# A change to a kernel

A Trainium2 kernel in raw Bass. Each change is traced through the code before it is run; then its result is given, and at the end why.

## The inputs

From the reference program:

~~~python
kernel_name = 'mk_gnn_preln_d4_gnn_r32_3cae65'
~~~

The reference program's inputs, by name, type and shape:

~~~text
x: float32 [3125, 128]
src: int32 [50000]
dst: int32 [50000]
edge_attr_64: float32 [50000, 64]
edge_weight: float32 [50000]
L0_gnn_fc_w: float32 [128, 128]
L0_gnn_fc_b: float32 [128]
L0_gnn_conv_w: float32 [2, 128, 128]
L0_gnn_conv_b: float32 [2, 128]
L0_gnn_bn_gamma: float32 [3, 128]
L0_gnn_bn_beta: float32 [3, 128]
L1_gnn_W_node: float32 [128, 128]
L1_gnn_W_edge: float32 [128, 64]
L1_gnn_a: float32 [4, 96]
L2_gnn_Wq: float32 [128, 128]
L2_gnn_bq: float32 [128]
L2_gnn_Wk: float32 [128, 128]
L2_gnn_bk: float32 [128]
L2_gnn_Wv: float32 [128, 128]
L2_gnn_bv: float32 [128]
L2_gnn_Wo: float32 [128, 128]
L2_gnn_bo: float32 [128]
L3_gnn_Wt: float32 [2, 128, 128]
L3_gnn_bt: float32 [2, 128]
L3_gnn_Wg: float32 [2, 128]
L3_gnn_bg: float32 [2]
~~~

## The kernel

This version passes the check below. Parts that the changes do not touch are left out, as marked.

~~~python
import concourse.bass as bass
from concourse import mybir
from contextlib import ExitStack
F32 = mybir.dt.float32
BF16 = mybir.dt.bfloat16
I32 = mybir.dt.int32
U32 = mybir.dt.uint32
U8 = mybir.dt.uint8
ALU = mybir.AluOpType
ACT = mybir.ActivationFunctionType
AX = mybir.AxisListType.X
P = 128
D = 128
# ... lines 14 to 65 left out
def parts_before(k):
    return groups_before(min(k, 4), ("sum",)) + (PACKS + 1) * max(k - 4, 0)
# ... lines 68 to 111 left out
def there(g, before=GROUPS):
    return not isinstance(g, int) or 0 <= g < before
def gnn_kernel(nc, x, src, dst, edge_attr, edge_weight, fc_w, fc_b, conv_w, conv_b, bn_gamma, bn_beta,
               W_node, W_edge, a_vec, Wq, bq, Wk, bk, Wv, bv, Wo, bo, Wt, bt, Wg, bg, out):
    ctx = ExitStack()
    with ctx:
# ... lines 118 to 136 left out
        HN = sb("HN", [P, NB, D])
# ... lines 138 to 143 left out
        ZT = big[:, 0:NP]
# ... lines 145 to 147 left out
        ACC = sb("ACC", [P, NB * AW])
        acc3 = ACC[:, :].rearrange("p (b f) -> p b f", b=NB)
# ... lines 150 to 158 left out
        dinv_out = sb("dinv_out", [P, NB])
# ... lines 160 to 172 left out
        cols = sb("cols", [P, 14])
# ... lines 174 to 178 left out
        S = arena[:, 3 * NB * D + NB * 8:3 * NB * D + NB * 8 + TILES * H]
# ... lines 180 to 234 left out
        last = sb("last", [P, TILES])
# ... lines 236 to 314 left out
        psum = ctx.enter_context(nc.psum_tensor("psum", [P, 4096], F32))
        bank = [psum[:, 512 * i:512 * (i + 1)] for i in range(8)]
# ... lines 317 to 378 left out
        s_gate_in = sem("s_gate_in")
        s_gate_out = sem("s_gate_out")
        s_back = sem("s_back")
        s_taken = sem("s_taken")
# ... lines 383 to 391 left out
        s_weighted = sem("s_weighted")
# ... lines 393 to 410 left out
        s_part = sem("s_part")
# ... lines 412 to 453 left out
        s_dve = sem("s_dve")
# ... lines 455 to 465 left out
        T_CH = [(c, min(4, NB - 4 * c)) for c in range((NB + 3) // 4)]
# ... lines 467 to 469 left out
        SUMS = {1: 0, 2: 1, 7: 2}
# ... lines 471 to 474 left out
        def back_bank(stage, c):
            return bank[(3, 4)[c % 2] if stage == 7 else 6 + before(stage, c, MADE) % 2]
        def side_bank(stage, c):
            return bank[(5, 6)[c % 2] if stage == 7 else 2 + before(stage, c, SIDE) % 2]
        def sums_of(k, c, n):
            if k in IN_PSUM:
                return bank[c][:, 0:n * P].rearrange("p (b f) -> p b f", b=n)
            return acc3[:, 4 * c:4 * c + n, 0:D]
        MADE = {0: 0, 1: 1, 2: 2, 3: 3, 5: 4, 6: 5, 7: 6}
        SIDE = {3: 0, 6: 1, 7: 2}
        CHUNKS = len(T_CH)
        def flow(*lanes):
            for slot in range(CHUNKS + max(lag for lag, _ in lanes)):
                for lag, work in lanes:
                    if 0 <= slot - lag < CHUNKS:
                        work(*T_CH[slot - lag])
        def before(stage, c, table):
            return CHUNKS * table[stage] + c
        @block.sync
        def _(sp):
# ... lines 495 to 512 left out
            for k, v in enumerate([fc_b, conv_b[0], conv_b[1], bn_gamma[0], bn_gamma[1], bn_gamma[2],
                                   bn_beta[0], bn_beta[1], bn_beta[2]]):
                sp.dma_start(cols[:, k:k + 1], v.rearrange("(p o) -> p o", o=1)).then_inc(s_load_w, 16)
            for k, v in enumerate([bo, bt[0], bt[1], Wg[0], Wg[1]]):
                sp.dma_start(cols[:, 9 + k:10 + k], v.rearrange("(p o) -> p o", o=1)).then_inc(s_load_w, 16)
# ... lines 518 to 522 left out
            def store(to, of, landed, c, n):
                if n == 4:
                    sp.dma_start(to[c * 4 * P:(c + 1) * 4 * P, :].rearrange("(b p) f -> p b f", p=P), of[:, 4 * c:4 * c + 4, :]).then_inc(landed, 16)
                else:
                    sp.dma_start(to[c * 4 * P:N, :], of[0:TAIL, 4 * c, :]).then_inc(landed, 16)
            assert T_CH[-1] == (CHUNKS - 1, 1)
# ... lines 529 to 533 left out
            for a, of in enumerate((later_block, blk_i[0:1, :])):
                sp.dma_start(where_dram.rearrange("o (n a w) -> o n a w", a=2, w=G)[:, :, a, :],
                             of.rearrange("o (n w) -> o n w", w=G)).then_inc(s_itemrow, 16)
# ... lines 537 to 544 left out
            for k in range(1, 4):
                for c, n in T_CH:
                    if k == 3:
                        sp.wait_ge(s_kv, 2 * c + (n + 1) // 2)
                    else:
                        sp.wait_ge(s_table, CHUNKS * (k if k < 3 else k - 1) + c + 1)
# ... lines 551 to 571 left out
            sp.wait_ge(s_turned, CHUNKS * TURNED[5] + 1)
# ... lines 573 to 578 left out
            for c, n in T_CH:
                sp.wait_ge(s_table, CHUNKS * (len(PASSES) - 1) + c + 1)
                store(out, X, s_out, c, n)
            sp.wait_ge(s_out, 16 * CHUNKS)
            for k in range(4):
                sp.wait_ge(s_stored[k], 16 * CHUNKS)
        @block.gpsimd
        def _(pool):
# ... lines 587 to 606 left out
            for k in range(4):
                pool.wait_ge(s_stored[k], 16 * CHUNKS)
                pool.wait_ge(s_idx, 1 if k == 0 else 3)
                idx = idx_u if k == 0 else idx_s
                for g in range(GROUPS):
# ... lines 612 to 617 left out
                    elif k in IN_PSUM:
                        to, landed = rows8[g % LONG], s_slot[g % LONG]
                        if g >= LONG:
                            pool.wait_ge(s_part, groups_before(k, ("sum",)) + g - LONG + 1)
                    else:
                        to, landed = rows[:, g % RING], s_rows[g % RING]
                        if g >= RING:
                            pool.wait_ge(s_part, g - RING + 1)
# ... lines 626 to 630 left out
        def _(act):
            done = [0]
# ... lines 633 to 636 left out
            def link(ins):
                done[0] += 1
                ins.then_inc(s_act, 1)
                act.wait_ge(s_act, done[0])
            def positive(c, n):
# ... lines 642 to 644 left out
            def spread_degrees(which, to):
                if which == 0:
                    act.wait_ge(s_degT, 1)
                    nc.scalar.activation(degrees[:, :, :].rearrange("p a n -> p (a n)"), bank[0][0:NB, 0:2 * P], ACT.Copy).then_inc(s_deg, 1)
                for c, n in T_CH:
                    act.wait_ge(s_spread, CHUNKS * which + c + 1)
                    nc.scalar.activation(to[:, c * 512:c * 512 + n * P], bank[c % 2][:, 0:n * P], ACT.Copy).then_inc(s_spreadc, 1)
            def turned(stage, func=ACT.Copy):
                def work(c, n):
                    g = before(stage, c, TURNED)
                    act.wait_ge(s_turned, g + 1)
                    nc.scalar.activation(FT[:, c * 512:c * 512 + n * P], bank[g % 2][:, 0:n * P], func).then_inc(s_ft, 1)
                return work
            def made(stage, bias=None):
                def work(c, n):
                    g = before(stage, c, MADE)
                    act.wait_ge(s_made, g + 1)
                    to, of = ZT[:, c * 512:c * 512 + n * P], made_bank(stage, c)[:, 0:n * P]
                    if bias is None:
                        nc.scalar.activation(to, of, ACT.Copy).then_inc(s_zt, 1)
# ... lines 665 to 670 stand in the diff
                    act.wait_ge(s_side, g + 1)
                    nc.scalar.activation(stat[:, 6, 4 * c:4 * c + n], side_bank(stage, c)[:, 0:n], ACT.Tanh,
                                         bias=bgb[:, stage - 6:stage - 5]).then_inc(s_side_read, 1)
                return work
            def only(chunk, work):
                return lambda c, n: work() if c == chunk else None
            act.wait_ge(s_uemm, 1)
            act.wait_ge(s_consts, 1)
            link(nc.scalar.activation(ue2[0:64, 0:4], bank[7][0:64, 0:4], ACT.Copy))
            link(nc.scalar.activation(ue2[64:128, 4:8], bank[7][64:128, 0:4], ACT.Copy))
            act.sem_inc(s_ue, 1)
            act.wait_ge(s_recbase, 1)
            def edge_scores(g, half):
                act.wait_ge(s_es, g + 1)
                act.sem_inc(s_gate, 1)
                nc.scalar.activation(rec[:, bass.ds(G * g, G), R_E:R_E + 4],
                                     bank[2 + half][0:LANES, 0:32].rearrange("p (c h) -> p c h", h=4), ACT.Copy).then_inc(s_esc, 1)
            def edge_features(i):
                buf = i % 2
                for half in range(2):
# ... lines 691 to 696 left out
                    nc.scalar.activation(eaT[:, half, :], bank[half][:, 0:4 * LANES], ACT.Copy).then_inc(s_eaTc, 1)
                    if g >= 1:
                        edge_scores(g - 1, 1 - half)
            def pair_counts(c):
                n = min(2, BATCHES - c)
                act.wait_ge(s_both, c + n)
                of = psum[:, 512 * (4 + c % 4):512 * (4 + c % 4 + n)].rearrange("p (g k) -> p g k", k=P)
                for j in range(4):
                    lo, hi = KEYS * j, KEYS * (j + 1)
                    nc.scalar.activation(upto[lo:hi, :, 4 * c:4 * (c + n)].rearrange("p s g -> p g s"), of[lo:hi, :, lo:lo + NB],
                                         ACT.Copy).then_inc(s_upto, 1)
            def turned_keys(b):
# ... lines 709 to 711 left out
                nc.scalar.activation(ohdF[b % 2], bank[4][:, 0:4 * LANES], ACT.Copy).then_inc(s_ohTc, 1)
# ... lines 713 to 724 left out
            def sort_records():
                def keep(g, half):
                    act.wait_ge(s_sorted, g + 1)
                    act.sem_inc(s_gate, 1)
                    nc.scalar.activation(recS[:, bass.ds(G * g, G), :],
                                         bank[2][:, 0:G * REC].rearrange("p (t r) -> p t r", r=REC), ACT.Copy).then_inc(s_perm, 1)
                for i in steps(act, PAIRS):
                    for half in range(2):
# ... lines 733 to 738 left out
                        for j in range(G):
                            nc.scalar.activation(signs[:, half, j, :], bank[j // 4][:, (j % 4) * P:(j % 4 + 1) * P], ACT.Sign,
                                                 scale=-1.0, bias=key[:, bass.ds(G * g + j, 1)],
# ... lines 742 to 747 left out
            def item_tables():
                for c in range(4):
# ... lines 750 to 752 left out
                    nc.scalar.activation(turned_fields[0:CHUNK_T, c].rearrange("p a e -> p (a e)"), bank[7][0:CHUNK_T, 0:3 * P], ACT.Copy).then_inc(s_itemc, 1)
                for w in range(2):
                    for e in range(2):
                        act.wait_ge(s_itemp, P_FIELDS + 2 * w + e + 1)
                        lo, hi = 512 * w, min(512 * (w + 1), FIRSTS)
                        nc.scalar.activation(ends[e][:, lo:hi], bank[7][:, 0:hi - lo], ACT.Copy).then_inc(s_itemc, 1)
            def item_counts():
                def keep(b, slot, i, peeled):
                    for part in range(2):
# ... lines 762 to 764 left out
                        nc.scalar.activation(packed[slot][:, 512 * part:512 * (part + 1)], bank[7][:, :], ACT.Copy).then_inc(s_itemc, 1)
# ... lines 766 to 780 left out
            def part_pass(k):
# ... lines 782 to 785 left out
                def transposed(g, half, slot, loads):
# ... lines 787 to 791 left out
                    nc.scalar.activation(o, dstb[:, slot, :, :].rearrange("p t n -> p (t n)"), ACT.Square,
                                         scale=-1.0, bias=lane[:, 0:1]).then_inc(s_sq, 1)
                    act.wait_ge(s_sq, n0 + g + 1)
                    nc.scalar.activation(o, o, ACT.Relu, scale=-1.0, bias=ones[:, 0:1]).then_inc(s_oht, 1)
                def run_edges(p, which):
                    if p0 or there(p - 2):
                        act.wait_ge(s_full, p0 + p - 1)
                    nc.scalar.activation(rst2[:, which, :], etab[:, bass.ds(p, 1), :].rearrange("p a e -> p (a e)"), ACT.Copy).then_inc(s_rst, 1)
                def block_edges(p, which):
                    if p0 or there(p - 2):
                        act.wait_ge(s_farg, p0 + p - 1)
                    nc.scalar.activation(newblk[:, which, 0:SLOTS * heads].rearrange("p (h t) -> p h t", t=SLOTS),
                                         mreset[:, bass.ds(SLOTS * p, SLOTS)].unsqueeze(1).to_broadcast([P, heads, SLOTS]), ACT.Copy).then_inc(s_newb, 1)
                def onehots(g, half):
# ... lines 806 to 808 left out
                    for j in range(G):
                        one = recS[:, bass.ds(G * g + j, 1), :].rearrange("p t r -> p (t r)")
                        nc.scalar.activation(OHF[:, half, j, :], iota[:, 0:P], ACT.Square, scale=-1.0,
# ... lines 812 to 814 left out
                    nc.scalar.activation(o, o, ACT.Relu, scale=-1.0, bias=ones[:, 0:1]).then_inc(s_ohf, 1)
                def exponents(p):
# ... lines 817 to 822 left out
                    for half in range(2):
# ... lines 824 to 828 left out
                        if k == 3:
                            nc.scalar.activation(to[:, :, sw + heads], last[:, bass.ds(2 * G * p + G * half, G)], ACT.Copy, scale=BIG).then_inc(s_mx, 1)
                        nc.scalar.activation(to[:, :, sw:sw + heads], lm16[:, G * half:G * half + G, 0:heads], ACT.Copy).then_inc(s_mx, 1)
                def leave(p, which, half):
# ... lines 833 to 836 left out
                    for c in range(3):
                        n = min(3, G - 3 * c)
                        nc.scalar.activation(sums[k][:, which, G * half + 3 * c:G * half + 3 * c + n, :],
                                             bank[c][:, 0:n * WW[k]].rearrange("p (t f) -> p t f", t=n), ACT.Copy).then_inc(s_sums, 1)
# ... lines 841 to 883 left out
                if k == 2:
                    act.wait_ge(s_kept, PAIRS)
                    for b0 in range(0, NB, G):
                        n = min(G, NB - b0)
                        _, lasts = nc.values_load_multi_w_load_instructions(
                            tlast_i[0:1, b0:b0 + n], engines=[act.engine], min_val=0, max_val=(PAIRS - 1) * 4 * SLOTS + SLOTS - 1,
                            skip_runtime_bounds_check_because="a block's last tile has a row of the table")
                        for j in range(n):
                            nc.scalar.activation(m3[:, b0 + j, 0:4],
                                                 rtab[:, bass.ds(lasts[j], 4 * SLOTS)].rearrange("p (h t) -> p h t", t=SLOTS)[:, :, 0],
                                                 ACT.Copy).then_inc(s_mall, 1)
            for c, n in enumerate([4, 3]):
                act.wait_ge(s_wt, c + 1)
                nc.scalar.activation(wT[:, 4 * c:4 * c + n, :].rearrange("p b f -> p (b f)"), bank[c][:, 0:n * P], ACT.Copy).then_inc(s_wtc, 1)
            root(); root()
            for layer in range(3):
                if layer == 0:
                    root()
                    flow((0, turned(0, ACT.Relu)), (1, only(0, root)), (1, made(0, cols[:, 0:1])))
                else:
# ... lines 904 to 906 left out
                    flow((0, made(layer, cols[:, layer:layer + 1])))
                answer(bnv[:, 3:4], bnv[:, 2:3], ACT.Sqrt)
                act.wait_ge(s_bnv, layer + 1)
                for c, n in T_CH:
                    to = HT if layer == 0 else FT
                    nc.scalar.activation(to[:, c * 512:c * 512 + n * P], ZT[:, c * 512:c * 512 + n * P], ACT.Relu,
                                         scale=bnv[:, 5:6], bias=bnv[:, 6:7]).then_inc(s_relu, 1)
                if layer == 0:
                    spread_degrees(0, hn1)
                    sort_records()
            root()
            flow((0, turned(3, ACT.Relu)), (1, only(0, root)), (1, made(3)))
            part_pass(2)
            answer(stat[:, 4:8, :].rearrange("p h b -> p b h"), m3[:, :, 0:4], ACT.Exp, scale=-1.0)
            root()
            flow((0, turned(4, ACT.Relu)), (1, only(0, root)))
            part_pass(3)
# ... lines 924 to 930 stand in the diff
                def work(c, n):
                    g = before(stage, c, TURNED)
                    if stage in LNS:
                        pe.wait_ge(s_normed, NB * LNS[stage] + 4 * c + n)
                    else:
                        pe.wait_ge(s_divided, c + 1)
                    if g >= 2:
                        pe.wait_ge(s_ft, g - 1)
                    for q in range(n):
                        last = nc.tensor.transpose(bank[g % 2][:, q * P:(q + 1) * P], HN[:, 4 * c + q, :], ident[:, :])
                    last.then_inc(s_turned, 1)
                return work
            def make(stage, w):
                def work(c, n):
                    g = before(stage, c, MADE)
                    if stage in (1, 2):
                        pe.wait_ge(s_weighted, before(stage, c, SUMS) + 1)
                    elif stage == 7:
                        pe.wait_ge(s_sum_in, c + 1)
                    else:
                        pe.wait_ge(s_ft, before(stage, c, TURNED) + 1)
                    if g >= 2:
                        pe.wait_ge(s_zt, g - 1)
                    nc.tensor.matmul(made_bank(stage, c)[:, 0:n * P], w, FT[:, c * 512:c * 512 + n * P], start=True, stop=True).then_inc(s_made, 1)
                return work
            def side(stage, of, column, width):
                def work(c, n):
                    g = before(stage, c, SIDE)
                    if stage == 3:
                        pe.wait_ge(s_ft, before(stage, c, TURNED) + 1)
                    else:
                        pe.wait_ge(s_zt, before(stage, c, MADE) + 1)
                    if g >= 2:
                        pe.wait_ge(s_side_read, g - 1)
                    if stage == 7 and c < 2:
                        pe.wait_ge(s_weighted, before(stage, 0, SUMS) + 6 + c)
                    for q in range(n):
                        last = nc.tensor.matmul(side_bank(stage, c)[:, q * width:(q + 1) * width], of[:, (4 * c + q) * P:(4 * c + q + 1) * P], column,
                                                start=True, stop=True)
                    last.then_inc(s_side, 1)
                return work
            def back(stage):
                def work(c, n):
                    g = before(stage, c, MADE)
                    if stage == 0:
                        pe.wait_ge(s_relu, c + 1)
                    elif stage < 3:
                        pe.wait_ge(s_hadd, CHUNKS * (stage - 1) + c + 1)
                    else:
# ... lines 980 to 985 stand in the diff
                    for q in range(n):
                        last = nc.tensor.transpose(back_bank(stage, c)[:, q * P:(q + 1) * P], of[:, (4 * c + q) * P:(4 * c + q + 1) * P], ident[:, :])
                    last.then_inc(s_back, 1)
                return work
            def degree_rows():
                pe.wait_ge(s_dinv, 1)
                nc.tensor.transpose(bank[0][0:NB, 0:P], dinv_in[:, :], ident[:, :])
                nc.tensor.transpose(bank[0][0:NB, P:2 * P], dinv_out[:, :], ident[:, :]).then_inc(s_degT, 1)
                pe.wait_ge(s_deg, 1)
            def spread_degrees(which):
                if which:
                    pe.wait_ge(s_sums, 3 * groups_before(len(PASSES), ("part",)))
                for c, n in T_CH:
                    g = CHUNKS * which + c
                    if c >= 2:
                        pe.wait_ge(s_spreadc, g - 1)
                    for q in range(n):
                        last = nc.tensor.matmul(bank[c % 2][:, q * P:(q + 1) * P], ident[0:NB, 4 * c + q:4 * c + q + 1].to_broadcast([NB, P]),
                                                degrees[:, which, :], start=True, stop=True)
                    last.then_inc(s_spread, 1)
                pe.wait_ge(s_spreadc, CHUNKS * (which + 1))
            def products(c, n):
                pe.wait_ge(s_ft, before(4, c, TURNED) + 1)
# ... lines 1009 to 1017 left out
            def queries():
                pe.wait_ge(s_kv, 2 * CHUNKS - 1)
# ... lines 1020 to 1054 left out
            def keys_across(n):
                if n >= 2:
                    pe.wait_ge(s_later, 4 * (n - 1))
                for j in range(4):
                    last = nc.tensor.matmul(bank[5 + 2 * (n % 2)][0:LANES, j * LANES:(j + 1) * LANES],
                                            e_key[:, 4 * n + j:4 * n + j + 1].to_broadcast([LANES, LANES]), ident[0:LANES, 0:LANES], start=True, stop=True)
# ... lines 1061 to 1114 left out
            for a, to in enumerate((bank[5][:, 0:TILES], bank[7][0:1, 0:TILES])):
                for i in range(7):
                    weights = weigh2[:, i, 0:1].to_broadcast([P, P]) if a == 0 else weigh2[:, i, 1:2]
# ... lines 1118 to 1149 left out
            def block_regs(g):
                _, vals = nc.values_load_multi_w_load_instructions(
                    blk_i[0:1, bass.ds(G * g, G)], engines=[pe.engine], min_val=0, max_val=NB - 1,
                    skip_runtime_bounds_check_because="the table holds min(count of blocks, NB - 1)")
# ... lines 1154 to 1173 left out
            def sum_pass(k):
                if k in IN_PSUM:
                    return long_pass(k)
                for i in steps(pe, ITERS):
                    for q in range(RING):
# ... lines 1179 to 1186 left out
                        last.then_inc(s_part, 1)
# ... lines 1188 to 1212 left out
                        last = nc.tensor.matmul(bank[7][:, 0:hi - lo], onesw[0:1, :], behind_row[:, lo:hi], start=False, stop=True)
                    last.then_inc(s_itemp, 1)
            def pack_items(b, slot, part):
                if part == 0:
                    pe.wait_ge(s_itemv, V_TILES + 2 * b + 2)
                pe.wait_ge(s_itemc, C_PICKS + 2 * b + part)
                for j in range(4):
                    lo, hi = P * (4 * part + j), P * (4 * part + j + 1)
                    last = nc.tensor.matmul(bank[7][:, P * j:P * (j + 1)], onehots[slot][0][:, lo:hi], onehots[slot][1][:, lo:hi],
                                            start=True, stop=True)
                last.then_inc(s_itemp, 1)
            def clear_sums(k):
                pe.wait_ge(s_free, {1: 1, 4: 2, 5: 3}[k])
                for c, n in T_CH:
                    nc.tensor.matmul(bank[c][:, 0:n * P], zero[0:1, 0:P], zero[0:1, 0:n * P], start=True, stop=False)
            def close_sums():
                for c, _ in T_CH:
                    last = nc.tensor.matmul(bank[c][:, 0:1], zero[0:1, 0:P], zero[0:1, 0:1], start=False, stop=True)
                return last
            def long_pass(k):
                edge_columns()
                clear_sums(k)
                for g, slot, i in eights(pe, 2):
                    vals = block_regs(g)
                    pe.wait_ge(s_ohw, G * (GROUPS + g + 1))
# ... lines 1238 to 1248 left out
                    last.then_inc(s_part, 1)
# ... lines 1250 to 1261 left out
            def turn_sums(c, n):
                pe.wait_ge(s_weighted, before(7, c, SUMS) + 1)
                if c >= 2:
                    pe.wait_ge(s_nodes, c - 1)
                for q in range(n):
                    last = nc.tensor.transpose(bank[(7, 0)[c % 2]][:, q * P:(q + 1) * P], acc3[:, 4 * c + q, 0:D], ident[:, :])
                last.then_inc(s_itemp, 1)
            def item_regs(q, half):
                _, vals = nc.values_load_multi_w_load_instructions(
                    where[0:1, G * (2 * q + half):G * (2 * q + half + 1)], engines=[pe.engine], min_val=0, max_val=NB - 1,
                    skip_runtime_bounds_check_because="the table holds block numbers of at most NB - 1")
# ... lines 1273 to 1275 left out
            def block_pass(k):
# ... lines 1277 to 1280 left out
                pe.wait_ge(s_table, CHUNKS * k)
                ahead = []
                for m, b in bites(k):
                    vals = ahead if b >= firsts else None
                    pe.wait_ge(s_cast, m + 1)
                    for j in range(PACK):
# ... lines 1287 to 1292 left out
                        elif j == 0 or w < NB * NB:
                            d, of = min(w, NB * NB - 1) // NB, min(w, NB * NB - 1) % NB
                            for part in (table[:, of * AW:of * AW + D], rest[:, of * D:(of + 1) * D], tail[:, of * D:(of + 1) * D]):
                                last = nc.tensor.matmul(psum[:, d * P:(d + 1) * P], item, high(part), start=False, stop=False)
                    last.then_inc(s_part, 1)
# ... lines 1298 to 1301 left out
                close_sums().then_inc(s_part, 1)
# ... lines 1303 to 1368 left out
            for layer in range(3):
                if layer == 0:
                    flow((0, turn(0)), (1, make(0, wfc[:, 0, :])))
                else:
                    flow((0, make(layer, wfc[:, layer, :])))
                flow((0, back(layer)))
# ... lines 1375 to 1379 left out
            flow((0, turn(3)), (1, make(3, wT[:, 0, :])), (1, side(3, FT, ust[:, :], 8)), (2, back(3)))
            pe.wait_ge(s_feat, 1)
            part_pass(2)
            flow((0, turn(4)), (1, products))
            queries()
            pe.wait_ge(s_q, CHUNKS)
            part_pass(3)
            flow((0, turn(5)), (1, make(5, wT[:, 4, :])), (2, back(5)))
# ... lines 1388 to 1392 left out
        def _(dve):
            done = [0]
            asked = [0]
            v = nc.vector
            def link(ins):
                done[0] += 1
                ins.then_inc(s_dve, 1)
                dve.wait_ge(s_dve, done[0])
            def queued(ins):
                done[0] += 1
                ins.then_inc(s_dve, 1)
# ... lines 1404 to 1423 left out
            for c in range(BATCHES):
                for of, to in ((e_blk, ohd), (e_sblk, ohs)):
                    v.tensor_tensor(to[:, BATCH * c:BATCH * (c + 1), :], iota[0:LANES, 0:KEYS].unsqueeze(1).to_broadcast([LANES, BATCH, KEYS]),
                                    of[:, BATCH * c:BATCH * (c + 1)].unsqueeze(2).to_broadcast([LANES, BATCH, KEYS]), ALU.is_equal).then_inc(s_keys, 1)
# ... lines 1428 to 1479 left out
            for b in range(BATCHES):
                if b >= 2:
                    dve.wait_ge(s_look, b - 1)
                v.tensor_tensor(counted[b % 2], upto[:, :, 4 * b:4 * b + 4].rearrange("p s q -> p q s").unsqueeze(2).to_broadcast([P, 4, 4, NB]),
                                quarter.unsqueeze(1).unsqueeze(3).to_broadcast([P, 4, 4, NB]), ALU.mult).then_inc(s_base, 1)
# ... lines 1485 to 1510 left out
            link(v.tensor_scalar(lane_diag[:, :, :], ident[:, :].unsqueeze(1).to_broadcast([P, 4, P]), lane[:, 0:1], None, ALU.mult))
# ... lines 1512 to 1553 left out
            for i in range(7):
                queued(v.tensor_scalar(begun[:, i, :], tile_start, quart[:, 0, i:i + 1], None, ALU.is_gt))
            for i in range(7):
                dve.wait_ge(s_dve, done[0] - 6)
                queued(v.scalar_tensor_tensor(within_tile[:, i, :], tile_start, quart[:, 1, i:i + 1], begun[:, i, :], ALU.is_lt, ALU.mult))
            dve.wait_ge(s_dve, done[0])
# ... lines 1560 to 1566 left out
            for i in rounds(dve, COLS // G // 10):
                for r in range(5):
                    if there(i - 1):
                        dve.wait_ge(s_hmm, 5 * i + r - 4)
                    for both in range(2):
                        g = 10 * i + 2 * r + both
                        for kind, (blk, loc) in enumerate(((e_blk[:, :], rec[:, :, R_DST]), (e_sblk[:, :], e_sloc[:, :]))):
                            buf = 4 * r + 2 * both + kind
                            v.tensor_tensor(ohlo[buf], counting.unsqueeze(1).to_broadcast([LANES, G, P]),
                                            loc[:, bass.ds(G * g, G)].unsqueeze(2).to_broadcast([LANES, G, P]), ALU.is_equal).then_inc(s_hoh, 1)
                            v.tensor_tensor(ohhi[buf], counting[:, 0:NB].unsqueeze(1).to_broadcast([LANES, G, NB]),
                                            blk[:, bass.ds(G * g, G)].unsqueeze(2).to_broadcast([LANES, G, NB]), ALU.is_equal).then_inc(s_hoh, 1)
# ... lines 1579 to 1588 left out
            link(v.reciprocal(dinv_out[:, :], stat[:, 3, :]))
            dve.sem_inc(s_dinv, 1)
            def per_node(s):
                return s.unsqueeze(2).to_broadcast([P, NB, D])
            ft3 = FT[:, :].rearrange("p (b f) -> p b f", b=NB)
            def norm_stats(c, n, half=HALF):
                for b in range(4 * c, 4 * c + n):
                    queued(v.bn_stats(lnst[:, b, :], X[:, b, :]))
                dve.wait_ge(s_dve, done[0])
                for b in range(4 * c, 4 * c + n):
                    queued(v.bn_aggr(meanvar[:, b, :], lnst[:, b, :]))
                if c + 1 == half:
                    norm_ask(0, 4 * half)
                elif c + 1 == CHUNKS:
# ... lines 1603 to 1605 left out
                elif c + 1 == CHUNKS:
                    norm_answer(4 * half, NB)
            def norm_ask(lo, hi):
                dve.wait_ge(s_dve, done[0])
# ... lines 1610 to 1612 left out
            def norm_answer(lo, hi):
                dve.wait_ge(s_sq_out, asked[0])
                link(v.reciprocal(stat[:, 4, lo:hi], stat[:, 3, lo:hi]))
                for b in range(lo, hi):
                    v.tensor_scalar(HN[:, b, :], X[:, b, :], meanvar[:, b, 0:1], stat[:, 4, b:b + 1], ALU.subtract, ALU.mult).then_inc(s_normed, 1)
            def chunk_of(t, c, n):
                return t[:, 4 * c:4 * c + n, :]
            def turned_back(stage, c, n):
                g = before(stage, c, MADE)
                dve.wait_ge(s_back, g + 1)
                return back_bank(stage, c)[:, 0:n * P].rearrange("p (b f) -> p b f", b=n)
            def add_to_x(stage):
                def work(c, n):
                    of = turned_back(stage, c, n)
                    v.tensor_tensor(chunk_of(X, c, n), chunk_of(X, c, n), of, ALU.add).then_inc(s_taken, 1)
                    dve.wait_ge(s_taken, before(stage, c, MADE) + 1)
                    norm_stats(c, n)
                return work
            def feature_chunk(t, c, n):
                return t[:, c * 512:c * 512 + n * P].rearrange("p (b f) -> p b f", b=n)
            def weighted_nodes(layer, c, n):
                if 4 * P * (c + 1) > NP - TILES * REC // 2:
                    dve.wait_ge(s_sorted, GROUPS)
                v.tensor_tensor(feature_chunk(FT, c, n), sums_of(layer - 1, c, n), chunk_of(HN, c, n), ALU.mult).then_inc(s_weighted, 1)
# ... lines 1637 to 1640 left out
            def table_by_degree(stage):
                def work(c, n):
                    of = turned_back(stage, c, n)
                    v.tensor_tensor(TAB[:, 4 * c:4 * c + n, 0:D], of, dinv_in[:, 4 * c:4 * c + n].unsqueeze(2).to_broadcast([P, n, D]),
                                    ALU.mult).then_inc(s_taken, 1)
                    dve.wait_ge(s_taken, before(stage, c, MADE) + 1)
                    dve.sem_inc(s_table, 1)
                return work
            def residual(layer):
                def work(c, n):
                    dve.wait_ge(s_relu, CHUNKS * layer + c + 1)
                    h = HT[:, c * 512:c * 512 + n * P]
                    v.tensor_tensor(h, h, FT[:, c * 512:c * 512 + n * P], ALU.add).then_inc(s_hadd, 1)
                return work
            def head_table(c, n):
                of = turned_back(3, c, n)
                g = before(3, c, SIDE)
                v.tensor_copy(TAB[:, 4 * c:4 * c + n, 0:D], of).then_inc(s_taken, 1)
                dve.wait_ge(s_side, g + 1)
                scores = bank[2 + g % 2][:, 0:8 * n].rearrange("p (b f) -> p b f", b=n)
                queued(v.tensor_copy(chunk_of(at4, c, n), scores[:, :, 4:8]))
                v.tensor_copy(TAB[:, 4 * c:4 * c + n, D:D + 4], scores[:, :, 0:4]).then_inc(s_side_read, 1)
                dve.wait_ge(s_taken, before(3, c, MADE) + 1)
                dve.wait_ge(s_side_read, g + 1)
                dve.wait_ge(s_dve, done[0])
                dve.sem_inc(s_table, 1)
            def gated_table(stage):
# ... lines 1668 to 1680 stand in the diff
                    whole = TAB[:, 4 * c:4 * c + n, 0:D]
                    link(v.tensor_tensor(feature_chunk(rest, c, n), whole, high(whole), ALU.subtract))
                    link(v.tensor_tensor(feature_chunk(tail, c, n), feature_chunk(rest, c, n), high(feature_chunk(rest, c, n)), ALU.subtract))
# ... lines 1684 to 1692 stand in the diff
                    return v.tensor_tensor(chunk_of(HN, c, n).rearrange("p b (h d) -> p b h d", h=heads), total[:, 4 * c:4 * c + n, :, 0:w],
                                           total[:, 4 * c:4 * c + n, :, w].unsqueeze(3).to_broadcast([P, n, heads, w]), ALU.mult)
                return work
            def compare(to, k, g):
                return v.tensor_tensor(to, (iota[:, 0:P] if k in HEADS else iota_p).unsqueeze(1).to_broadcast([P, G, P]),
                                       records(k)[:, bass.ds(G * g, G), R_DST].unsqueeze(2).to_broadcast([P, G, P]), ALU.is_equal)
            def block_regs(g, n=G):
                _, vals = nc.values_load_multi_w_load_instructions(
                    blk_i[0:1, bass.ds(G * g, n)], engines=[dve.engine], min_val=0, max_val=NB - 1,
                    skip_runtime_bounds_check_because="the table holds min(count of blocks, NB - 1)")
# ... lines 1703 to 1708 left out
            def diagonals(g, half):
                if there(g - 2):
                    dve.wait_ge(s_keyb, g - 1)
                v.tensor_tensor(dgb[:, half, :, :], ident_p.unsqueeze(1).to_broadcast([P, G, P]),
                                recU[:, bass.ds(G * g, G), R_DST].unsqueeze(2).to_broadcast([P, G, P]), ALU.mult).then_inc(s_dg, 1)
            def permutations(g, half):
# ... lines 1715 to 1717 left out
                v.tensor_tensor(permb[:, half, :, :], iota2_p.unsqueeze(1).to_broadcast([P, G, P]),
                                sgnsum[:, half, :].unsqueeze(2).to_broadcast([P, G, P]), ALU.is_equal).then_inc(s_rk, 1)
            def edge_start():
                link(v.tensor_copy(dcol, recS[:, :, R_DST]))
                dve.sem_inc(s_dcol, 1)
                queued(v.memset(last[:, :], 1.0))
                queued(v.memset(etab[:, :, :], -BIG))
                link(v.tensor_copy(spread.rearrange("p (t h) -> p t h", h=H), ident[:, :].unsqueeze(2).to_broadcast([P, P, H])))
            def edge_columns():
                dve.wait_ge(s_dT, 1)
                rest = TILES - 3 * P
                queued(v.tensor_scalar(dT[:, 0:3 * P], bank[7][:, 0:3 * P], BIG, None, ALU.mult))
                queued(v.tensor_scalar(dT[0:rest, 3 * P:4 * P], bank[7][0:rest, 3 * P:4 * P], BIG, None, ALU.mult))
                queued(v.tensor_copy(dTb[:, 0:3, :].rearrange("p c e -> p (c e)"), bank[7][:, 0:3 * P]))
                queued(v.tensor_copy(dTb[0:rest, 3, :], bank[7][0:rest, 3 * P:4 * P]))
                queued(v.memset(steps_[:, :, 0:1], -BIG))
                dve.wait_ge(s_dve, done[0])
                dve.sem_inc(s_dTr, 1)
                queued(v.tensor_tensor(steps_[:, 0:3, 1:P], dT4[:, 0:3, 0:P - 1], dT4[:, 0:3, 1:P], ALU.subtract))
                queued(v.tensor_tensor(steps_[0:rest, 3, 1:P], dT4[0:rest, 3, 0:P - 1], dT4[0:rest, 3, 1:P], ALU.subtract))
# ... lines 1738 to 1770 left out
            def long_pass(k):
                parts = groups_before(k, ("sum",))
                def prepare(g, slot):
                    if there(g - LONG):
                        dve.wait_ge(s_part, parts + g - LONG + 1)
# ... lines 1776 to 1779 left out
                dve.wait_ge(s_dve, done[0])
# ... lines 1781 to 1807 left out
                dve.wait_ge(s_part, parts + GROUPS)
            def block_pass(k):
                parts = parts_before(k)
                dve.wait_ge(s_dve, done[0])
                dve.sem_inc(s_free, 1)
                for m, b in bites(k):
                    dve.wait_ge(s_bite[m // 2 % 4], bite_loads(m))
                    if m >= HELD:
                        dve.wait_ge(s_part, parts + m - PACKS * (k - 4) - HELD + (1 if m - PACKS * (k - 4) >= HELD else 0))
                    v.tensor_copy((bite16 if b < FIRSTS // PACK else bite32)[m % HELD], bite8[m % LONG]).then_inc(s_cast, 1)
                dve.wait_ge(s_part, parts + PACKS + 1)
            def sum_pass(k, weighted):
                if k in IN_PSUM:
                    return long_pass(k)
                def prepare(g, q):
                    if there(g - RING):
                        dve.wait_ge(s_part, g - RING + 1)
# ... lines 1825 to 1834 left out
                queued(v.tensor_copy(iota_p, iota[:, 0:P]))
                queued(v.tensor_copy(iota2_p, iota2))
                queued(v.tensor_copy(ident_p, ident[:, :]))
# ... lines 1838 to 1841 left out
                dve.wait_ge(s_stored[0], 16 * CHUNKS)
                diagonals(0, 0)
                for i in rounds(dve, ITERS):
                    for q in range(RING):
# ... lines 1846 to 1853 left out
                        dve.wait_ge(s_part, g + 1)
# ... lines 1855 to 1864 left out
            def part_pass(k):
# ... lines 1866 to 1928 left out
                def weigh(p, half, slot):
# ... lines 1930 to 1935 left out
                    v.tensor_tensor(heads_of(weighed[k][:, half, :, :], k)[:, :, :, 0:w], part.rearrange("p t (h d) -> p t h d", h=heads),
                                    ex.unsqueeze(3).to_broadcast([P, G, heads, w]), ALU.mult).then_inc(s_msg, 1)
# ... lines 1938 to 1978 left out
                def rescale(p, which, first):
# ... lines 1980 to 1987 left out
                    v.tensor_tensor(heads_of(own, k), heads_of(own, k),
                                    f[:, 1:SLOTS, :].unsqueeze(3).to_broadcast([P, 2 * G, heads, w + 1]), ALU.mult).then_inc(s_scale, 1)
# ... lines 1990 to 2121 left out
                if k == 2:
                    dve.wait_ge(s_mall, NB)
                    link(v.tensor_scalar(stat[:, 0, :], hist[:, 0, :], 1.0, None, ALU.min))
                    link(v.tensor_tensor(m3[:, :, 0:4], m3[:, :, 0:4], stat[:, 0, :].unsqueeze(2).to_broadcast([P, NB, 4]), ALU.mult))
# ... lines 2126 to 2132 left out
            flow((0, norm_stats))
            for layer in range(3):
                def channel_stats(c, n):
                    dve.wait_ge(s_zt, before(layer, c, MADE) + 1)
                    queued(v.bn_stats(bnst[:, c, :], ZT[:, c * 512:min(N, c * 512 + 512)]))
                if layer == 0:
                    flow((0, channel_stats))
                else:
                    dve.wait_ge(s_spreadc, CHUNKS)
                    flow((0, lambda c, n: weighted_nodes(layer, c, n)), (2, lambda c, n: sorted_rows() if layer == 1 and c == 2 else None), (3, channel_stats))
                dve.wait_ge(s_dve, done[0])
# ... lines 2144 to 2147 left out
                link(v.tensor_tensor(bnv[:, 5:6], bnv[:, 4:5], cols[:, 3 + layer:4 + layer], ALU.mult))
                link(v.tensor_tensor(bnv[:, 7:8], bnv[:, 0:1], bnv[:, 5:6], ALU.mult))
                link(v.tensor_tensor(bnv[:, 6:7], cols[:, 6 + layer:7 + layer], bnv[:, 7:8], ALU.subtract))
                dve.sem_inc(s_bnv, 1)
                if layer == 0:
                    flow((0, table_by_degree(0)))
                elif layer == 1:
                    flow((0, residual(1)), (2, table_by_degree(1)))
                else:
                    flow((0, residual(2)), (2, add_to_x(2)))
                if layer < 2:
                    sum_pass(layer, True)
            flow((0, head_table))
# ... lines 2161 to 2164 left out
            link(v.tensor_tensor(stat[:, 4:8, :], stat[:, 4:8, :], stat[:, 0, :].unsqueeze(1).to_broadcast([P, 4, NB]), ALU.mult))
# ... lines 2166 to 2168 left out
            def add_divided(c, n):
                link(divided(c, n))
                link(v.tensor_tensor(chunk_of(X, c, n), chunk_of(X, c, n), chunk_of(HN, c, n), ALU.add))
                norm_stats(c, n, 2)
            flow((0, add_divided))
            for c, n in T_CH:
                for h in range(0, n, 2):
                    r, m = 2 * c + h // 2, min(2, n - h)
                    dve.wait_ge(s_qkv, r + 1)
                    v.tensor_tensor(QKV[:, 4 * c + h:4 * c + h + m, D:3 * D], bank[4 + r % 4][:, 0:2 * D * m].rearrange("p (b f) -> p b f", b=m),
                                    bqkv[:, 1:3, :].rearrange("p a f -> p (a f)").unsqueeze(1).to_broadcast([P, m, 2 * D]), ALU.add).then_inc(s_kv, 1)
            for c, n in T_CH:
                dve.wait_ge(s_qkv, 2 * CHUNKS - 1 + c + 1)
                v.scalar_tensor_tensor(chunk_of(HN, c, n), bank[4 + c % 4][:, 0:n * D].rearrange("p (b f) -> p b f", b=n), 0.25,
                                       bqkv[:, 0, :].unsqueeze(1).to_broadcast([P, n, D]), ALU.mult, ALU.add).then_inc(s_q, 1)
            total = part_pass(3)
            link(v.tensor_scalar(total[:, :, :, 16], total[:, :, :, 16], 1.0e-30, None, ALU.max))
            link(v.reciprocal(total[:, :, :, 16], total[:, :, :, 16]))
            divided = heads_divided(total, 8)
# ... lines 2188 to 2201 stand in the diff
                link(v.scalar_tensor_tensor(chunk_of(X, c, n), chunk_of(HN, c, n), 0.0, chunk_of(X, c, n), ALU.max, ALU.add))
                dve.sem_inc(s_table, 1)
            flow((0, result))
_INS = ['x', 'src', 'dst', 'edge_attr_64', 'edge_weight', 'L0_gnn_fc_w', 'L0_gnn_fc_b', 'L0_gnn_conv_w', 'L0_gnn_conv_b',
        'L0_gnn_bn_gamma', 'L0_gnn_bn_beta', 'L1_gnn_W_node', 'L1_gnn_W_edge', 'L1_gnn_a', 'L2_gnn_Wq', 'L2_gnn_bq',
        'L2_gnn_Wk', 'L2_gnn_bk', 'L2_gnn_Wv', 'L2_gnn_bv', 'L2_gnn_Wo', 'L2_gnn_bo', 'L3_gnn_Wt', 'L3_gnn_bt',
        'L3_gnn_Wg', 'L3_gnn_bg']
def kernel(**inputs):
    import numpy as _np
    import concourse.bacc as _bacc
# ... lines 2212 to 2223 left out
~~~

## The check

Each version is built for the chip and then run in the instruction-level simulator with its race detector on. The run must end, and the outputs must be finite and agree with the reference within bounds. A version can fail by a data race, a semaphore race, a deadlock, NaN or inf, wrong values, a read of memory that it has not written, or a refusal by the build. The simulator fills memory that was never written with NaN and refuses most reads of bytes that still belong to an earlier tile. The race detector takes semaphore waits and drains, with what follows from them, as order. Queue order serves between TensorE's matmuls and transposes, except in the row-tile case below; on another engine it does not order a compute instruction's write after an earlier compute instruction's read, whatever the distance. It also counts as data races, when nothing orders them, two engines on one PSUM bank and 32-partition quadrant, reads included; two matmuls from different row tiles of one tiling mode into one bank and quadrant; and two Pool instructions in which different Q7 cores both read or both write the same 16 partitions, the cores being counted from each operand's start partition. A wait on an engine's compute instruction covers its earlier compute instructions. Most reads of SBUF or PSUM bytes last written under another tensor's name are refused, padding included.

## Change 1, to the kernel above

~~~diff
--- before.py
+++ after.py
@@ -665,6 +665,19 @@
                     else:
                         nc.scalar.activation(to, of, ACT.Identity, bias=bias).then_inc(s_zt, 1)
                 return work
+            def scaled_sums(k):
+                def work(c, n):
+                    if c == 0:
+                        act.wait_ge(s_part, parts_before(k + 1))
+                    for q in range(n):
+                        last = nc.scalar.activation(acc3[:, 4 * c + q, 0:D], sums_of(k, c, n)[:, q, :], ACT.Copy,
+                                                    scale=dinv_out[:, 4 * c + q:4 * c + q + 1])
+                    last.then_inc(s_weighted, 1)
+                return work
+            def kept_nodes(c, n):
+                act.wait_ge(s_back, before(7, c, MADE) + 1)
+                nc.scalar.activation(HN[:, 4 * c:4 * c + n, :], back_bank(7, c)[:, 0:n * P].rearrange("p (b f) -> p b f", b=n),
+                                     ACT.Copy).then_inc(s_gate_in, 1)
             def gates(stage):
                 def work(c, n):
                     g = before(stage, c, SIDE)
@@ -924,7 +937,8 @@
             flow((0, turned(5)), (1, made(5, cols[:, 9:10])))
             root()
             flow((0, turned(6, ACT.Relu)), (1, only(0, root)), (1, made(6, cols[:, 10:11])), (2, gates(6)))
-            flow((0, positive), (2, made(7, cols[:, 11:12])), (3, gates(7)))
+            flow((0, scaled_sums(4)), (2, positive), (4, made(7, cols[:, 11:12])), (5, gates(7)), (6, kept_nodes))
+            flow((0, scaled_sums(5)))
         @block.tensor
         def _(pe):
             def turn(stage):
@@ -980,6 +994,8 @@
                         pe.wait_ge(s_zt, g + 1)
                     if g >= 2:
                         pe.wait_ge(s_taken, g - 1)
+                    if stage == 7 and c >= 2:
+                        pe.wait_ge(s_gate_in, c - 1)
                     if stage == 7 and c < 2:
                         pe.wait_ge(s_weighted, before(stage, 0, SUMS) + 4 + c)
                     of = HT if stage < 3 else ZT
@@ -1668,13 +1684,9 @@
                 def work(c, n):
                     of = turned_back(stage, c, n)
                     g = before(stage, c, SIDE)
-                    if stage == 7:
-                        v.tensor_copy(chunk_of(HN, c, n), of).then_inc(s_gate_in, 1)
                     dve.wait_ge(s_side_read, g + 1)
                     v.tensor_tensor(stat[:, 7, 4 * c:4 * c + n], stat[:, 6, 4 * c:4 * c + n], dinv_out[:, 4 * c:4 * c + n], ALU.mult).then_inc(s_gate_out, 1)
                     dve.wait_ge(s_gate_out, g - CHUNKS + 1)
-                    if stage == 7:
-                        dve.wait_ge(s_gate_in, c + 1)
                     v.tensor_tensor(TAB[:, 4 * c:4 * c + n, 0:D], of, stat[:, 7, 4 * c:4 * c + n].unsqueeze(2).to_broadcast([P, n, D]),
                                     ALU.mult).then_inc(s_taken, 1)
                     dve.wait_ge(s_taken, before(stage, c, MADE) + 1)
@@ -1684,9 +1696,9 @@
                     dve.sem_inc(s_table, 1)
                 return work
             def with_neighbours(c, n):
-                for b in range(4 * c, 4 * c + n):
-                    queued(v.scalar_tensor_tensor(HN[:, b, :], sums_of(5, c, n)[:, b - 4 * c, :], dinv_out[:, b:b + 1], HN[:, b, :], ALU.mult, ALU.add))
-                dve.wait_ge(s_dve, done[0])
+                dve.wait_ge(s_gate_in, c + 1)
+                dve.wait_ge(s_weighted, before(7, 0, SUMS) + CHUNKS + c + 1)
+                link(v.tensor_tensor(chunk_of(HN, c, n), acc3[:, 4 * c:4 * c + n, 0:D], chunk_of(HN, c, n), ALU.add))
             def heads_divided(total, heads):
                 w = D // heads
                 def work(c, n):
@@ -2188,14 +2200,11 @@
             flow((0, lambda c, n: divided(c, n).then_inc(s_divided, 1)), (3, add_to_x(5)))
             flow((0, gated_table(6)))
             block_pass(4)
-            def next_sums(c, n):
-                v.tensor_tensor(acc3[:, 4 * c:4 * c + n, 0:D], sums_of(4, c, n), dinv_out[:, 4 * c:4 * c + n].unsqueeze(2).to_broadcast([P, n, D]),
-                                ALU.mult).then_inc(s_weighted, 1)
             def next_nodes(c, n):
                 dve.wait_ge(s_itemp, P_PICKS + 2 * PACKS + c + 1)
                 v.tensor_tensor(feature_chunk(FT, c, n), bank[(7, 0)[c % 2]][:, 0:n * P].rearrange("p (b f) -> p b f", b=n),
                                 feature_chunk(ZT, c, n), ALU.add).then_inc(s_nodes, 1)
-            flow((0, next_sums), (3, next_nodes), (7, gated_table(7)))
+            flow((0, next_nodes), (4, gated_table(7)))
             block_pass(5)
             def result(c, n):
                 with_neighbours(c, n)
~~~

### Trace

1. Hunks in diff order.
 - ACT gains `scaled_sums(k)`: reads `bank[c]` through `sums_of`, writes `acc3`, waits `s_part`, increments `s_weighted`. It also gains `kept_nodes`: waits `s_back`, reads `back_bank(7, c)` (bank 3 or 4), writes `HN`, increments `s_gate_in`.
 - ACT's stage 7 flow becomes lanes 0, 2, 4, 5, 6, followed by `flow((0, scaled_sums(5)))`.
 - PE `back`: stage 7 with c >= 2 also waits `s_gate_in` for c - 1.
 - DVE `gated_table`: the copy into `HN` and its wait go.
 - DVE `with_neighbours`: waits `s_gate_in` and `s_weighted`, then adds `acc3` to `HN`.
 - DVE: `next_sums` goes; the flow becomes `(0, next_nodes), (4, gated_table(7))`.

2. Sizes. `side` at stage 7, c = 1 waits for `s_weighted` at `before(7,0,SUMS) + 7`. The sums occupy banks 0 to CHUNKS-1, and `turn_sums` uses banks 7 and 0. This fits CHUNKS = 7, with sums in banks 0 to 6 and NB = 25. `before(7,0,SUMS)` is 14.

3. `scaled_sums(4)`, start. ACT at c = 0 waits `s_part` for `parts_before(5)`, which is `parts_before(4) + PACKS + 1`. That is the value DVE awaits at the end of `block_pass(4)`, raised by `close_sums().then_inc(s_part, 1)`. All accumulation into banks 0 to 6 is therefore over before the first read. An activation from PSUM to SBUF with a `[P,1]` SBUF `scale` is legal, both being F32 as far as the printed lines show. `dinv_out` was written long before by a linked reciprocal.

4. Do two engines incrementing `s_weighted` make a semaphore race? DVE gives 1 to 14 in layers 1 and 2. PE's `make(1)` and `make(2)` wait for all 14 before the later parts that ACT waits on. ACT's increments 15 to 21 follow those. Pass 5's 22 to 28 come from ACT alone. This question closes on `pe.wait_ge(s_weighted, before(stage, c, SUMS) + 1)`.

5. Do the freed banks still have cover? `back` c = 0 writes bank 3 after 18, meaning chunk 3 has been read; c = 1 writes bank 4 after 19. `side` takes banks 5 and 6 after 20 and 21. `turn_sums(1)` writes bank 0 after 16. The stage 7 `made_bank` line is left out; elimination suggests banks 1 and 2. `make(7)` waits `s_sum_in`. `positive(0)` sits in ACT slot 2 after `scaled_sums` 0 to 2, so a wait on it would cover the reads of banks 0 to 2. The increment itself is in left-out lines.

6. Could the new slots deadlock? ACT slot 4 runs scaled(4), positive(2), made(0); slot 5 runs scaled(5), positive(3), made(1), gates(0); slot 6 runs scaled(6), positive(4), made(2), gates(1), kept(0). `side(0)` needs count 20 from slot 5, which needs made(0) and positive(2); PE's `side(0)` already needs `s_zt`, which lay behind positive(2) before as well. `side(1)` needs 21, the first item of slot 6, behind gates(0) and positive(3), both available. `back(2)` needs kept(0), behind made(2), gates(1) and positive(4). The old order also put made(2) behind positive(4). DVE keeps the distance of 4 between `next_nodes` and `gated_table`. PE's lags for stage 7 are left out, so this is only consistent, not proven; no cycle appears in the printed lines.

7. Who reads bank 3 at stage 7, chunk 0? PE writes it in `back(0)` and raises `s_back`. DVE then runs
 `v.tensor_tensor(TAB[:, 4 * c:4 * c + n, 0:D], of, stat[:, 7, ...]` with `of` in `bank[3]`. ACT runs `kept_nodes(0)`, whose source is also `back_bank(7, 0)` = `bank[3]`. Both span all 128 partitions. Before the change DVE did both reads, so no pair of engines met on the bank. Does anything order them now?
 - ACT's own wait is `act.wait_ge(s_back, before(7, c, MADE) + 1)`, which holds for both readers alike.
 - DVE waits `s_back`, then `s_side_read` for g + 1, from ACT's gates(0). That is in slot 5; kept(0) is in slot 6, after it. The wait covers gates(0) and earlier, not kept(0).
 - From DVE to ACT, the order would need ACT to see `s_taken` or something after it. Before kept(0), ACT waits through positive(4) on DVE's `next_nodes(4)`. In DVE slot 4 that comes before gated(0), since the lane order is `next_nodes`, then `gated_table`. It does not cover gated(0)'s read.
 - made(2) and gates(1) depend on PE's make(2) and side(1). Neither waits for `s_taken` of stage 7 chunk 0; only `back(2)` does, and made(2) and gates(1) do not need it.
 - The removed `dve.wait_ge(s_gate_in, c + 1)` was the one wait that could have put DVE behind kept(c).
 So the two reads of bank 3 are unordered. The Trainium skill's PSUM page says that two different engines on one bank and quadrant at once raise `PSUM_COLLISION`, with ScalarE read against VectorE read included.

8. Middle trip, c = 3: bank 4. gated(3) waits gates(3); kept(3) in ACT slot 9 follows gates(3). By then positive has ended at chunk 6, so even less of DVE's progress is awaited. `back(5)` waits both `s_taken` for chunk 3 and `s_gate_in` 4, which protects the overwrite but does not separate the readers. Last trip, c = 6, bank 3: the same pair, unordered.

9. A second place: `clear_sums(5)` writes banks 0 to 6 after `pe.wait_ge(s_free, 3)`. DVE raises it in `block_pass(5)` after waiting its own `s_dve`. `back(6)` waits `s_gate_in` 5, covering kept(4) at most. kept(5) reads bank 4 and kept(6) reads bank 3; DVE first waits `s_gate_in` in `with_neighbours`, after pass 5. Nothing printed puts the clearing matmuls behind these reads. The lines 1277 to 1280 are left out; this is a further likely race, met later.

10. `with_neighbours`: the add waits `s_gate_in` for c + 1 and `s_weighted` for 14 + 7 + c + 1, so both inputs have landed. `scaled_sums(5)` overwrites `acc3` after `s_part` reaches `parts_before(6)`; PE's `turn_sums` reads precede that increment in its queue. The arithmetic agrees with the old form: sum times `dinv_out`, plus `HN`.

11. Weighing. Values, counts and operands look right, and no cycle is visible. The fault met first is the unordered pair of `kept_nodes` and `gated_table(7)` on banks 3 and 4, present from chunk 0 on every schedule, as no wait separates them. The clearing of banks 3 and 4 in pass 5 would be a second race. The forecast is a data race reported as two engines on one PSUM bank.

Verdict before the run: it fails with a data race (chance of passing: 4 in 100).

### Result

The version failed with a data race.

~~~text
PsumBankConflict: PSUM bank conflict (core 0): DVE READ(psum) and the earlier Activation READ(psum) both use PSUM bank 3, partitions 0-31, and nothing orders them: the earlier instruction is Activation instruction #3066 and engine DVE is only synchronized with Activation instructions through #3062.
Prior Instruction I-12017 : ACT Activation wait:S[s_back]>=43 out=[dt.float32@HN_set:[[3200, 128], [1, 512]]] in=[dt.float32@psum_set+1536:[[4096, 128], [1, 512]], 0, 1, 0] func=ActivationFunctionType.Copy  update:S[s_gate_in]++1
Current Instruction I-58063 : DVE TensorTensor wait:S[s_gate_out]>=8 out=[dt.float32@arena_set+6400:[[16456, 128], [136, 4], [1, 128]]] in=[dt.float32@psum_set+1536:[[4096, 128], [1, 512]], dt.float32@stat_set+175:[[200, 128], [1, 4], [0, 128]]] op=AluOpType.mult  update:S[s_taken]++1
~~~

## Trying a fix

Step 7 names this pair: Activation #3066 is `kept_nodes(0)`, waiting `s_back` 43; the DVE multiply waiting `s_gate_out` 8 is `gated_table(7)`, chunk 0. Both read bank 3, and DVE knows Activation only through #3062. Restoring the deleted `s_gate_in` wait also covers step 9's clearing.

~~~diff
--- before.py
+++ after.py
@@ -1688,4 +1688,6 @@
                     v.tensor_tensor(stat[:, 7, 4 * c:4 * c + n], stat[:, 6, 4 * c:4 * c + n], dinv_out[:, 4 * c:4 * c + n], ALU.mult).then_inc(s_gate_out, 1)
                     dve.wait_ge(s_gate_out, g - CHUNKS + 1)
+                    if stage == 7:
+                        dve.wait_ge(s_gate_in, c + 1)
                     v.tensor_tensor(TAB[:, 4 * c:4 * c + n, 0:D], of, stat[:, 7, 4 * c:4 * c + n].unsqueeze(2).to_broadcast([P, n, D]),
                                     ALU.mult).then_inc(s_taken, 1)
~~~

Each stage 7 multiply now follows `kept_nodes` of its chunk, and `s_free` for pass 5 follows all seven copies. `kept_nodes(c)` lies behind `positive(c + 4)`, likely fed by `next_nodes(c + 4)`, which DVE issues before `gated_table(7)` of chunk c. `back(c + 2)` already waited for both readers. The left-out tensor lags still leave a deadlock possible, and later lines may hide another race, but passing is more likely. Chance of passing: 83 in 100.

The patched version passed the check.

The pass confirms for the simulator that the wait orders bank 3's and bank 4's two readers and builds without deadlock; the patched version was not run on a chip. The patch cures the fault. It gives up any start of a stage 7 table multiplication before its chunk's copy, but keeps the moved copy and scaling. Clearing for pass 5 is covered through `s_free`, which no run tested alone. The wait on `s_gate_in` in `with_neighbours` is now redundant.

## Why change 1 failed

The rule comes from the message and the Trainium skill's PSUM page: two engines on one PSUM bank and 32-partition quadrant must be ordered, reads included.

Before the change DVE made both reads itself; the change moved one to Activation and deleted the wait on `s_gate_in` that would have ordered the two.

A chip would be harmed whenever the reads overlap: the page reports status 1004 and mostly wrong data.

The trace in hindsight. The forecast of the failure was right, and step 7 decided it.

The counts hold: 14 for `before(7, 0, SUMS)`, bank 4 at c = 3, and `s_gate_in` 5 at `back(6)`. NB = 25 is confirmed by the message's row of 3200.

Steps 5, 6 and 7 rested partly on left-out lines for `positive`, `made_bank` and the tensor engine's stage 7 lags, and step 9 on those of `block_pass`.

Step 9's second fault, `clear_sums(5)` against `kept_nodes(5)` and `kept_nodes(6)`, was not run to a message. The pass of the patched version settles the deadlock doubt of step 6 for the simulator only.

To carry over. When one of two reads of a PSUM bank and 32-partition quadrant moves to another engine, check that the two readers are ordered against each other, directly or through a chain of waits, besides the producer before both, and that the next writer there is ordered after every read of the moved reader, the last chunks included.
